# A change to a kernel

A Trainium2 kernel in raw Bass. Each change is traced through the code before it is run; then its result is given, and at the end why.

## The inputs

From the reference program:

~~~python
kernel_name = 'mk_seq_postln_d2_jaxref_r8_e1b290'
~~~

The reference program's inputs, by name, type and shape:

~~~text
L0_attn_x: float32 [2, 1024, 128]
L0_attn_w_qkv: float32 [384, 128]
L0_attn_b_qkv: float32 [384]
L0_attn_w_out: float32 [128, 128]
L0_attn_b_out: float32 [128]
L0_ffn_Wqkv: float32 [6, 128, 3072]
L0_ffn_q_scale: float32 [6, 64]
L0_ffn_k_scale: float32 [6, 64]
L0_ffn_Wo: float32 [6, 1024, 128]
L0_ffn_ln_g: float32 [6, 128]
L0_ffn_ln_b: float32 [6, 128]
L0_ffn_W1: float32 [6, 128, 682]
L0_ffn_b1: float32 [6, 682]
L0_ffn_W2: float32 [6, 341, 128]
L0_ffn_b2: float32 [6, 128]
L1_attn_bind_key: float32 [128]
L1_attn_unbind_key: float32 [128]
L1_attn_gate: float32 [1]
L1_attn_decay: float32 []
L1_ffn_router_w: float32 [8, 128]
L1_ffn_wg: float32 [8, 128, 512]
L1_ffn_wu: float32 [8, 128, 512]
L1_ffn_wd: float32 [8, 512, 128]
~~~

## The kernel

This version passes the check below. Parts that the changes do not touch are left out, as marked.

~~~python
import concourse.bass as bass
from concourse import mybir
from contextlib import ExitStack
import numpy as np
F32, BF16, I32 = mybir.dt.float32, mybir.dt.bfloat16, mybir.dt.int32
ALU, AF, AX = mybir.AluOpType, mybir.ActivationFunctionType, mybir.AxisListType
P = 128
B, SEQ, D = 2, 1024, 128
TB = SEQ // P
TILES = B * TB
DEPTH, HEADS, DH, WINDOW = 6, 16, 64, 32
INNER = HEADS * DH
# ... lines 13 to 18 left out
PARTS = 3
GH = 4
# ... lines 21 to 28 left out
def layernorm_all(nc, src, dst, scratch, label="ln"):
    ctx = ExitStack()
    with ctx:
        def sb(name, shape):
            return ctx.enter_context(nc.sbuf_tensor(name, shape, F32))
        mean, var, rstd, half = (sb(f"{label}_{n}", [P, TILES]) for n in ("mean", "var", "rstd", "half"))
# ... lines 35 to 38 left out
        def wide(t):
            return t[:, :].unsqueeze(2).broadcast_to([P, TILES, D])
        @block.vector
        def _(dve):
# ... lines 43 to 56 left out
        def _(act):
# ... lines 58 to 60 left out
        def _(pool):
            pool.wait_ge(step, 6)
            pool.tensor_tensor(rstd[:, :], var[:, :], half[:, :], ALU.pow).then_inc(rooted, 1)
def project_heads(nc, env, w, V):
    X, ident = env["X"], env["ident"]
    ctx = ExitStack()
    with ctx:
        def sb(name, shape, dt=F32):
            return ctx.enter_context(nc.sbuf_tensor(name, shape, dt))
        def sem(name):
            return ctx.enter_context(nc.semaphore(name))
# ... lines 72 to 90 left out
        def _(sp):
# ... lines 92 to 105 left out
            sp.dma_start(bv[:, :], bqkv[2 * D:3 * D].rearrange("(a n) -> a n", a=1).broadcast_to([P, D])).then_inc(loaded, 16)
# ... lines 107 to 115 left out
        def _(pe):
# ... lines 117 to 140 left out
        def _(act):
# ... lines 142 to 155 left out
        def _(dve):
# ... lines 157 to 179 left out
            for n in range(4):
                dve.wait_ge(v_ready, n + 1)
                dve.tensor_tensor(V[:, 4 * n:4 * n + 4, :], bank[n][:, :].rearrange("p (t n) -> p t n", t=4),
                                  bv[:, :].unsqueeze(1).broadcast_to([P, 4, D]), ALU.add).then_inc(v_kept, 1)
            dve.wait_ge(v_kept, 4)
def causal_attention(nc, env, w, V, O):
    identb, ident = env["identb"], env["ident"]
# ... lines 187 to 191 left out
    NS = GH * TB
    LEAD, MAX_AT, OUT_AT = NS + 12, 2, 21
    SLOTS_G, RING = 4, 8
    KROWS = STACK + PARTS
    ctx = ExitStack()
    with ctx:
        def sb(name, shape, dt=F32):
            return ctx.enter_context(nc.sbuf_tensor(name, shape, dt))
        def sem(name):
            return ctx.enter_context(nc.semaphore(name))
        QS = [sb(f"q_stack{r}", [P, GH, SEQ], BF16) for r in range(SLOTS_G)]
        KS = [sb(f"k_stack{r}", [P, GH, SEQ], BF16) for r in range(SLOTS_G)]
        cm = sb("causal_by_query", [P, 2, P], BF16)
        NM = sb("minus_max", [P, NS])
        NL = sb("max_left", [P, NS])
        NP = sb("max_parts", [P, PARTS * NS], BF16)
        MT = sb("max_rows", [PARTS * NS, P], BF16)
        PTr = [sb(f"probs_by_key{r}", [P, 512]) for r in range(RING)]
        Vs = [sb(f"v_group{r}", [P, TB, GH, 32]) for r in range(2)]
        OS = sb("out_rows", [P, SEQ])
        den = sb("denominator", [P, 2, TB * GH])
        S = [ctx.enter_context(nc.psum_tensor(f"pS{r}", [P, SEQ], F32)) for r in range(2)]
        ST = [ctx.enter_context(nc.psum_tensor(f"pT{r}", [P, 512], F32)) for r in range(2)]
        OT = [ctx.enter_context(nc.psum_tensor(f"pO{r}", [P, 512], F32)) for r in range(2)]
        ones_set = [sem("ones_set_v"), sem("ones_set_p")]
        v_cleared = sem("v_cleared")
        mask_in = sem("mask_in")
        stacks = [sem(f"stacks{r}") for r in range(SLOTS_G)]
        s_ready = sem("s_ready")
        s_free = sem("s_free")
        parts_done = sem("parts_done")
        rows_out = sem("rows_out")
        rows_in = sem("rows_in")
        v_copied = sem("v_copied")
        st_ready = sem("st_ready")
        exp_done = sem("exp_done")
        pv_done = sem("pv_done")
        o_kept = sem("o_kept")
        den_done = sem("den_done")
        block = ctx.enter_context(nc.Block())
        def ge(eng, sm, value):
            if value >= 1:
                eng.wait_ge(sm, value)
        def first_of(it):
            return 0 if it == 0 else NS if it == 1 else 2 * NS + 1 + (NS + 2) * (it - 2) if it <= GROUPS else first_of(GROUPS) + 2
        def rows_at(it, u):
            return first_of(it) + u + (it >= 1 and u > MAX_AT) + (it >= 2 and u > OUT_AT)
        def maxima_at(g):
            return first_of(g + 1) + (MAX_AT + 1 if g + 1 < GROUPS else 0)
        def output_at(g):
            it = g + 2
            return first_of(it) + (OUT_AT + 2 if it < GROUPS else 1 if it == GROUPS else 0)
        def chunks_by(it, u):
            return max(0, min(GROUPS * NT, (NS * it + u + 1 - LEAD) * NT // NS))
        NLD = 2 * PARTS * PARTS
        @block.sync
        def _(sp):
            def load_stacks(g):
                r0, c0, r = (g % 4) * (GH * AD), (g // 4) * SEQ, g % SLOTS_G
                sp.wait_ge(ones_set[r % 2], r // 2 + 1)
                ge(sp, st_ready, NT * (g - SLOTS_G + 1))
                for j in range(PARTS):
                    for k in range(PARTS):
                        at = (j * PARTS + k) * AD
                        sp.dma_start(QS[r][at:at + AD, :, :], w["stacked"][0, j, r0:r0 + GH * AD, c0:c0 + SEQ].rearrange("(h d) n -> d h n", d=AD))\
                            .then_inc(stacks[r], 16)
                        sp.dma_start(KS[r][at:at + AD, :, :], w["stacked"][1, k, r0:r0 + GH * AD, c0:c0 + SEQ].rearrange("(h d) n -> d h n", d=AD))\
                            .then_inc(stacks[r], 16)
            def load_maxima(g):
                sp.wait_ge(s_free, maxima_at(g) + 1)
                sp.dma_start(w["maxima"].rearrange("(r n) -> r n", n=P), MT[:, :]).then_inc(rows_out, 16)
                sp.wait_ge(rows_out, 16 * g + 16)
                sp.dma_start(QS[g % SLOTS_G][STACK:KROWS, :, :], w["maxima"].rearrange("(p h n) -> p h n", p=3, h=GH)).then_inc(rows_in, 16)
            sp.dma_start(cm[:, :, :], w["causal"]).then_inc(mask_in, 16)
            for g in range(SLOTS_G):
                load_stacks(g)
            for g in range(GROUPS):
                load_maxima(g)
                if g >= 1 and g - 1 + SLOTS_G < GROUPS:
                    load_stacks(g - 1 + SLOTS_G)
# ... lines 272 to 277 stand in the diff
                if u == 0:
                    pe.wait_ge(stacks[r], 16 * NLD * (g // SLOTS_G + 1))
                ge(pe, s_free, at - 1)
                n = (qt + 1) * P
                for c in range(0, n, 512):
                    pe.matmul(S[at % 2][:, c:min(n, c + 512)], QS[r][0:STACK, h, qt * P:n],
                              KS[r][0:STACK, h, c:min(n, c + 512)], start=True, stop=True, skip_group_check=True)
                pe.matmul(S[at % 2][:, n - P:n], identb[:, :], cm[:, 0, :], start=False, stop=True, skip_group_check=True)\
                    .then_inc(s_ready, 1)
            def turn_maxima(g):
                at = maxima_at(g)
                pe.wait_ge(parts_done, 4 * g + 4)
                pe.wait_ge(s_free, at - 1)
                pe.transpose(S[at % 2][0:PARTS * NS, 0:P // 2].bitcast(BF16), NP[:, :], identb[:, :]).then_inc(s_ready, 1)
            def turn_output(g):
                at = output_at(g)
                pe.wait_ge(o_kept, 2 * g + 2)
                pe.wait_ge(s_free, at - 1)
                for t in range(TB):
                    mm = pe.transpose(S[at % 2][:, t * P:(t + 1) * P], OS[:, t * P:(t + 1) * P], ident[:, :])
                mm.then_inc(s_ready, 1)
            def chunk(n):
                g, (kt, q0, q1), h = n // NT, QUADS[n % NT // GH], n % GH
                r = g % SLOTS_G
                if n % NT == 0:
                    pe.wait_ge(rows_in, 16 * g + 16)
                ge(pe, exp_done, n - 1)
                mm = pe.matmul(ST[n % 2][:, 0:q1 - q0], KS[r][0:KROWS, h, kt * P:(kt + 1) * P], QS[r][0:KROWS, h, q0:q1],
                               start=True, stop=True, skip_group_check=True)
                if q0 == kt * P:
                    mm = pe.matmul(ST[n % 2][:, 0:P], identb[:, :], cm[:, 1, :], start=False, stop=True, skip_group_check=True)
                mm.then_inc(st_ready, 1)
            def values(q):
                g, (kt, q0, q1) = q // NQ, QUADS[q % NQ]
                qc = q0 // 512
                if q % NQ == 0:
                    pe.wait_ge(v_copied, g + 1)
                    ge(pe, o_kept, 2 * g - 1)
                if q % NQ == 2:
                    ge(pe, o_kept, 2 * g)
                pe.wait_ge(exp_done, GH * q + GH)
                for h in range(GH):
                    mm = pe.matmul(OT[qc][32 * h:32 * h + 32, q0 - 512 * qc:q1 - 512 * qc], Vs[g % 2][:, kt, h, :],
# ... lines 321 to 332 stand in the diff
                        chunk(n)
                        if n % GH == 1 and n > GH:
                            values((n - GH - 1) // GH)
                    done = chunks_by(it, u)
                    if it == GROUPS + 1 and done == GROUPS * NT and chunks_by(it, u - 1) < done:
                        values(GROUPS * NQ - 1)
                    if 2 <= it and u == OUT_AT:
                        turn_output(it - 2)
        @block.scalar
        def _(act):
            def keep_output(g, qc):
                act.wait_ge(pv_done, NQ * g + (6 if qc == 0 else NQ))
                ge(act, s_ready, output_at(g - 1) + 1 if g else 0)
                act.activation(OS[:, 512 * qc:512 * qc + 512], OT[qc][:, :], AF.Copy).then_inc(o_kept, 1)
            for n in range(GROUPS * NT):
                kt, q0, q1 = QUADS[n % NT // GH]
                ge(act, pv_done, n // GH - 1 if n >= RING else 0)
                act.wait_ge(st_ready, n + 1)
                act.activation(PTr[n % RING][:, 0:q1 - q0], ST[n % 2][:, 0:q1 - q0], AF.Exp, scale=float(AD) ** -0.5).then_inc(exp_done, 1)
                if n % NT == 7 * GH + 3:
                    keep_output(n // NT, 0)
                if n % NT == GH + 3 and n > NT:
                    keep_output(n // NT - 1, 1)
            keep_output(GROUPS - 1, 1)
        @block.vector
        def _(dve):
            for r in (0, 2):
                dve.memset(KS[r][64:96, :, :], 1.0).then_inc(ones_set[0], 1)
            def largest(g, u):
                at = rows_at(g, u)
                dve.wait_ge(s_ready, at + 1)
                if u == 0:
                    ge(dve, parts_done, 4 * g)
                c = u // TB * TB + TURNS[u % TB]
                dve.tensor_reduce(NM[:, c:c + 1], S[at % 2][:, 0:(TURNS[u % TB] + 1) * P], AX.X, ALU.max, negate=True).then_inc(s_free, 1)
            def split_maxima(g):
                n = 4 * g
                if g:
                    dve.wait_ge(s_ready, maxima_at(g - 1) + 1)
                dve.wait_ge(s_free, rows_at(g, NS - 1) + 1)
                dve.tensor_copy(NP[:, 0:NS], NM[:, :]).then_inc(parts_done, 1)
                dve.wait_ge(parts_done, n + 1)
                dve.tensor_tensor(NL[:, :], NM[:, :], NP[:, 0:NS], ALU.subtract).then_inc(parts_done, 1)
                dve.wait_ge(parts_done, n + 2)
                dve.tensor_copy(NP[:, NS:2 * NS], NL[:, :]).then_inc(parts_done, 1)
                dve.wait_ge(parts_done, n + 3)
                dve.tensor_tensor(NP[:, 2 * NS:3 * NS], NL[:, :], NP[:, NS:2 * NS], ALU.subtract).then_inc(parts_done, 1)
            def keep_maxima(g):
                at = maxima_at(g)
                dve.wait_ge(s_ready, at + 1)
                ge(dve, rows_out, 16 * g)
                dve.tensor_copy(MT[:, :], S[at % 2][0:PARTS * NS, 0:P // 2].bitcast(BF16)).then_inc(s_free, 1)
            def divide(g):
                at = output_at(g)
                dve.wait_ge(s_ready, at + 1)
                o4 = S[at % 2][:, :].rearrange("p (t h d) -> p t h d", t=TB, h=GH)
                dn = [den[:, k, :].rearrange("p (t h) -> p t h", t=TB) for k in range(2)]
                if g:
                    dve.wait_ge(s_free, output_at(g - 1) + 1)
                dve.tensor_scalar(dn[0].unsqueeze(3), o4[:, :, :, AD:AD + 1], 1e-8, None, ALU.add).then_inc(den_done, 1)
                dve.wait_ge(den_done, 2 * g + 1)
                dve.reciprocal(dn[1], dn[0]).then_inc(den_done, 1)
                dve.wait_ge(den_done, 2 * g + 2)
                r0, c0 = (g // 4) * TB, (g % 4) * (GH * AD)
                dve.tensor_tensor(O[:, r0:r0 + TB, c0:c0 + GH * AD].rearrange("p t (h d) -> p t h d", h=GH), o4[:, :, :, 0:AD],
                                  dn[1].unsqueeze(3).broadcast_to([P, TB, GH, AD]), ALU.mult).then_inc(s_free, 1)
            for it in range(GROUPS + 2):
                if it == GROUPS:
                    keep_maxima(GROUPS - 1)
                for u in range(NS):
                    if it < GROUPS:
                        largest(it, u)
                    if 1 <= it < GROUPS and u == MAX_AT:
                        keep_maxima(it - 1)
                    if 2 <= it and u == OUT_AT:
                        divide(it - 2)
                if it < GROUPS:
                    split_maxima(it)
            dve.wait_ge(s_free, output_at(GROUPS - 1) + 1)
        @block.gpsimd
        def _(pool):
# ... lines 414 to 427 left out
def project_out(nc, env, w, O, Z):
    X, ident = env["X"], env["ident"]
    ctx = ExitStack()
    with ctx:
        def sb(name, shape, dt=F32):
            return ctx.enter_context(nc.sbuf_tensor(name, shape, dt))
        def sem(name):
            return ctx.enter_context(nc.semaphore(name))
# ... lines 436 to 444 left out
        def _(sp):
            sp.dma_start(wo[:, :], w["a_w_out"]).then_inc(loaded, 16)
            sp.dma_start(bo[:, :], w["a_b_out"].rearrange("(a n) -> a n", a=1).broadcast_to([P, D])).then_inc(loaded, 16)
        @block.tensor
        def _(pe):
# ... lines 450 to 462 left out
        def _(act):
# ... lines 464 to 469 left out
        def _(dve):
            dve.wait_ge(loaded, 32)
            dve.tensor_tensor(X[:, :, :], X[:, :, :], bo[:, :].unsqueeze(1).broadcast_to([P, TILES, D]), ALU.add).then_inc(xb, 1)
# ... lines 473 to 501 left out
def window_layers(nc, env, w):
# ... lines 503 to 505 left out
    X, ident, identb = env["X"], env["ident"], env["identb"]
# ... lines 507 to 516 left out
    with ctx:
        def sb(name, shape, dt=F32):
            return ctx.enter_context(nc.sbuf_tensor(name, shape, dt))
# ... lines 520 to 525 left out
        def banks(name):
            return [ctx.enter_context(nc.psum_tensor(f"{name}{r}", [P, 512], F32)) for r in range(2)]
# ... lines 528 to 597 left out
        def load_layer(sp, l):
# ... lines 599 to 602 left out
            for j, (src, h) in enumerate((("q_scale", 0), ("q_scale", 1), ("k_scale", 0), ("k_scale", 1))):
                s = o + SC_AT + j * DH
                if h == 0:
                    sp.dma_start(W[:, s:s + DH], w[src][l:l + 1, :].broadcast_to([P, DH])).then_inc(done, 16)
                else:
                    sp.dma_start(W[:, s:s + 32], w[src][l:l + 1, 32:64].broadcast_to([P, 32])).then_inc(done, 16)
                    sp.dma_start(W[:, s + 32:s + 64], w[src][l:l + 1, 0:32].broadcast_to([P, 32])).then_inc(done, 16)
# ... lines 610 to 626 left out
        def _(sp):
# ... lines 628 to 645 left out
        def pe_body(pe, r):
# ... lines 647 to 660 left out
            def T(c, p, k):
# ... lines 662 to 665 left out
                for j in range(4):
                    mm = pe.matmul(C[c % 2][:, j * P:(j + 1) * P], qk(s, c)[:, j * P:(j + 1) * P], ident[:, :],
                                   start=(j == 0), stop=True, is_transpose=True, skip_group_check=True)
                mm.then_inc(t_ready[c], 1)
            def S(u, p, k):
# ... lines 671 to 675 left out
                for hp in range(4):
                    for wi in range(4):
                        j, wp = wi % 2, wi // 2
                        o = s % 2 * P + 32 * wi
                        mm = pe.matmul(C[u][64 * j:64 * j + 64, hp * P + 64 * wp:hp * P + 64 * wp + 64],
                                       qT[:, 4 * u + hp, wi, :, :], KT[:, 4 * u + hp, o:o + 64],
                                       start=False, stop=True, skip_group_check=True)
# ... lines 683 to 692 left out
            def PV(u, p, k):
# ... lines 694 to 698 left out
                for hp in range(4):
                    out = Db[u][:, hp * P:(hp + 1) * P].rearrange("p (w j q) -> p j w q", w=2, j=2)
                    for j in range(2):
                        for b in range(2):
                            h = 8 * u + 2 * hp + b
                            mm = pe.matmul(out[64 * b:64 * b + 64, j], (Vs, Vn)[j][s % 3][:, h * DH:(h + 1) * DH],
                                           PTz[:, 4 * u + hp, 2 * j + b, :, :], start=True, stop=True, skip_group_check=True)
# ... lines 706 to 729 left out
            def hidden(p, at1, ready):
                for f, n in FFC:
                    o = F[0][0:n, f * 2 * P:(f + 1) * 2 * P] if f < 2 else F[1][0:n, 0:2 * P]
                    mm = pe.matmul(o, slot(tile(p, 0), at1 + f * P, n), xnTm[:, :], start=True, stop=True, skip_group_check=True)
# ... lines 734 to 828 left out
        def _(pe):
# ... lines 830 to 843 left out
        def act_body(act, r):
# ... lines 845 to 882 left out
            def mk(u, p, k):
# ... lines 884 to 887 left out
                act.activation(C[u][:, :].rearrange("p (h k) -> p h k", h=4), mask[:, s % TB, :].unsqueeze(1).broadcast_to([P, 4, P]),
# ... lines 889 to 971 left out
        def _(act):
# ... lines 973 to 986 left out
        def dve_body(dve, r):
            def rot(c, p, k):
# ... lines 989 to 996 left out
                dve.tensor_tensor(t1[c % 2][:, :].rearrange("p (h g d) -> p h g d", g=2, d=32), a,
                                  tabl[s % 2][:, j].unsqueeze(1).broadcast_to([P, 8, 2, 32]), ALU.mult)
                dve.tensor_tensor(t2[c % 2][:, :].rearrange("p (h g d) -> p h g d", g=2, d=32), a[:, :, ::-1, :],
                                  tabl[s % 2][:, j + 1].unsqueeze(1).broadcast_to([P, 8, 2, 32]), ALU.mult).then_inc(rotated[c], 1)
# ... lines 1001 to 1009 left out
            def nw(p):
# ... lines 1011 to 1020 left out
                for it in range(3):
# ... lines 1022 to 1026 left out
                    if it == 2:
                        for c in range(4):
                            ge(dve, scaled[c], 2 * (p - 1))
                    dve.scalar_tensor_tensor(y if it < 2 else rn[p % 2][:, :], z, 1.5, y, ALU.add, ALU.mult)\
                        .then_inc(newton_step if it < 2 else rn_done, 1)
# ... lines 1032 to 1039 left out
            def sub(u, p, k):
# ... lines 1041 to 1045 left out
                dve.tensor_tensor(E[s % 3][:, 8 * u:8 * u + 8, :], C[u][:, :].rearrange("p (h k) -> p h k", k=64),
                                  top[:, u, :].unsqueeze(2).broadcast_to([P, 8, 64]), ALU.subtract).then_inc(subbed[u], 1)
# ... lines 1048 to 1153 left out
        def _(dve):
# ... lines 1155 to 1165 left out
        def pool_body(pool, r):
# ... lines 1167 to 1182 left out
            def sc(c, p, k):
# ... lines 1184 to 1190 left out
                pool.tensor_tensor(v, v, rn[p % 2][:, o:o + 8].unsqueeze(2).broadcast_to([P, 8, DH]), ALU.mult).then_inc(scaled[c], 1)
            def norm(p, k):
# ... lines 1193 to 1196 left out
                pool.tensor_tensor(E[s % 3][:, :, :], E[s % 3][:, :, :], ri[k][:, :].unsqueeze(2).broadcast_to([P, 16, 64]), ALU.mult)\
# ... lines 1198 to 1226 left out
        def _(pool):
# ... lines 1228 to 1239 left out
def residual_and_memory(nc, env, w):
# ... lines 1241 to 1244 left out
    with ctx:
        def sb(name, shape, dt=F32):
            return ctx.enter_context(nc.sbuf_tensor(name, shape, dt))
        def sem(name):
            return ctx.enter_context(nc.semaphore(name))
# ... lines 1250 to 1272 left out
        def _(sp):
            for n in range(CH):
                sp.dma_start(T[:, chunk(n), :], w["aside"][:, chunk(n), :]).then_inc(aside_in[n], 16)
            for k, key in enumerate(("bind", "unbind")):
                rows = w["circulant"][k].rearrange("(p n) -> p n", n=2 * D + 1)
                for half_row in range(2):
                    sp.dma_start(rows[:, half_row * D:(half_row + 1) * D],
                                 w[key].rearrange("(a n) -> a n", a=1).broadcast_to([P, D])).then_inc(spread, 16)
            sp.dma_start(gate[:, :], w["gate"].rearrange("(a n) -> a n", a=1).broadcast_to([P, 1])).then_inc(gate_in, 16)
            sp.dma_start(dcy[:, 0:1], w["decay"].rearrange("(a n) -> a n", a=1).broadcast_to([P, 1])).then_inc(gate_in, 16)
# ... lines 1283 to 1287 left out
        def _(pe):
# ... lines 1289 to 1314 left out
        def _(act):
# ... lines 1316 to 1343 left out
        def _(pool):
# ... lines 1345 to 1360 left out
        def _(dve):
# ... lines 1362 to 1373 left out
            def scan(n):
# ... lines 1375 to 1378 left out
                dve.tensor_tensor_scan(holo[:, first:first + CT * P], dcy[:, 5:6].broadcast_to([P, CT * P]), bank[n][:, :],
# ... lines 1380 to 1446 left out
def routed_experts(nc, env, w, Z):
# ... lines 1448 to 1454 left out
    with ctx:
        def sb(name, shape, dt=F32):
            return ctx.enter_context(nc.sbuf_tensor(name, shape, dt))
        def sem(name):
            return ctx.enter_context(nc.semaphore(name))
# ... lines 1460 to 1520 left out
        def _(sp):
# ... lines 1522 to 1551 left out
        def _(pe):
# ... lines 1553 to 1602 left out
            def down(e):
# ... lines 1604 to 1606 left out
                for col, row, k, first in CHUNKS[e % 2]:
                    for f in range(FC):
                        mm = pe.matmul(Y[e % 2][row:row + k, col:col + D], hT[e % 2][:, f, first:first + k], WD[:, e, f, :],
                                       start=(f == 0), stop=(f == FC - 1), skip_group_check=True)
# ... lines 1611 to 1622 left out
        def _(act):
# ... lines 1624 to 1672 left out
        def _(pool):
# ... lines 1674 to 1700 left out
        def _(dve):
# ... lines 1702 to 1706 left out
            def wide(v):
                return v.unsqueeze(2).broadcast_to([P, TILES, EX])
# ... lines 1709 to 1734 left out
            link(dve.tensor_tensor(both[:, :, :, :], oh[:, :, :, :], wt[:, :, :].unsqueeze(3).broadcast_to([P, TOPK, TILES, EX]), ALU.mult))
# ... lines 1736 to 1744 left out
            for i in range(BIT_STEPS):
                T, nxt = acc[i % 2], acc[(i + 1) % 2]
                dve.tensor_tensor(cand[:, :].bitcast(I32), bits[:, i, :], T[:, 0:1].bitcast(I32).broadcast_to([P, 3]), ALU.bitwise_or)\
# ... lines 1748 to 1761 left out
            for k in range(2):
                dve.tensor_tensor_scan(along[:, k, :], unit[:, 0:1].broadcast_to([P, P]), over[:, k, :], 0.0, ALU.mult, ALU.add).then_inc(chain, 1)
# ... lines 1764 to 1774 left out
            slot_value = bank[0][:, 0:P].rearrange("p (t e) -> p t e", e=EX).unsqueeze(1).broadcast_to([P, TOPK, TILES, EX])
# ... lines 1776 to 1779 left out
            numbers = cst[:, HIGH_AT:HIGH_AT + SLOT_TILES].unsqueeze(1).broadcast_to([P, PICKS, SLOT_TILES])
            dve.tensor_tensor(eqH[:, :, :], high2[:, :].unsqueeze(2).broadcast_to([P, PICKS, SLOT_TILES]), numbers, ALU.is_equal)\
                .then_inc(eq_done, 1)
            link(dve.scalar_tensor_tensor(low1[:, :], high2[:, :], -float(P), V[:, :], ALU.mult, ALU.add))
            for c in range(0, PICKS, 8):
                dve.tensor_tensor(hotL[:, c:c + 8, :], count_tab[:, 0, :].unsqueeze(1).broadcast_to([P, 8, P]),
                                  low1[:, c:c + 8].unsqueeze(2).broadcast_to([P, 8, P]), ALU.is_equal).then_inc(hot_done, 1)
                if c == 0:
                    dve.wait_ge(eq_done, 1)
                    dve.tensor_tensor(hotR[:, :, 1, :], eqH[:, :, :],
                                      cst[:, PICK_AT:PICK_AT + PICKS].unsqueeze(2).broadcast_to([P, PICKS, SLOT_TILES]), ALU.mult)\
# ... lines 1791 to 1801 left out
            def summed(b):
# ... lines 1803 to 1805 left out
                dve.tensor_tensor(pair, pair, wt[:, :, t0:t1].rearrange("p k t -> p t k").unsqueeze(3).broadcast_to([P, t1 - t0, TOPK, D]), ALU.mult)\
# ... lines 1807 to 1824 left out
def load_tokens(nc, w, X, ident, identb):
    ctx = ExitStack()
    with ctx:
# ... lines 1828 to 1831 left out
        def _(sp):
# ... lines 1833 to 1836 left out
        def _(dve):
            dve.wait_ge(loaded, 32)
            dve.tensor_copy(identb[:, :], ident[:, :]).then_inc(cast, 1)
            dve.wait_ge(cast, 1)
def set_aside(nc, w, X):
    ctx = ExitStack()
    with ctx:
# ... lines 1844 to 1846 left out
        def _(sp):
            sp.dma_start(w["aside"], X[:, :, :]).then_inc(copied, 16)
            sp.wait_ge(copied, 16)
def program(nc, w):
# ... lines 1851 to 1856 left out
    with ctx:
        def tokens(scope, name):
            return scope.enter_context(nc.sbuf_tensor(name, [P, TILES, D], F32))
        X = tokens(ctx, "tokens")
        ident = ctx.enter_context(nc.sbuf_tensor("ident", [P, P], F32))
        identb = ctx.enter_context(nc.sbuf_tensor("ident_bf16", [P, P], BF16))
        env = {"X": X, "ident": ident, "identb": identb}
        load_tokens(nc, w, X, ident, identb)
# ... lines 1865 to 1906 left out
~~~

## The check

Each version is built for the chip and then run in the instruction-level simulator with its race detector on. The run must end, and the outputs must be finite and agree with the reference within bounds. A version can fail by a data race, a semaphore race, a deadlock, NaN or inf, wrong values, a read of memory that it has not written, or a refusal by the build. The simulator fills memory that was never written with NaN and refuses most reads of bytes that still belong to an earlier tile. The race detector takes semaphore waits and drains, with what follows from them, as order. Queue order serves between TensorE's matmuls and transposes, except in the row-tile case below; on another engine it does not order a compute instruction's write after an earlier compute instruction's read, whatever the distance. It also counts as data races, when nothing orders them, two engines on one PSUM bank and 32-partition quadrant, reads included; two matmuls from different row tiles of one tiling mode into one bank and quadrant; and two Pool instructions in which different Q7 cores both read or both write the same 16 partitions, the cores being counted from each operand's start partition. A wait on an engine's compute instruction covers its earlier compute instructions. Most reads of SBUF or PSUM bytes last written under another tensor's name are refused, padding included.

## Change 1, to the kernel above

~~~diff
--- before.py
+++ after.py
@@ -272,6 +272,9 @@
         @block.tensor
         def _(pe):
             pe.wait_ge(mask_in, 16)
+            def filler(n):
+                for _ in range(n):
+                    pe.matmul(ST[1][:, 0:2 * P], identb[:, :], cm[:, :, :], start=True, stop=True, skip_group_check=True)
             def row_block(g, u):
                 h, qt = u // TB, TURNS[u % TB]
                 at, r = rows_at(g, u), g % SLOTS_G
@@ -321,12 +324,16 @@
                                    PTr[(GH * q + h) % RING][:, 0:q1 - q0], start=(kt == 0), stop=True, skip_group_check=True)
                 mm.then_inc(pv_done, 1)
             done = 0
+            pe.wait_ge(stacks[0], 16 * (NLD * 2 // 3))
+            filler(40)
             for it in range(GROUPS + 2):
                 if it == GROUPS:
                     turn_maxima(GROUPS - 1)
                 for u in range(NS):
                     if it < GROUPS:
                         row_block(it, u)
+                        if NS * it + u + 1 < LEAD:
+                            filler(4)
                     if 1 <= it < GROUPS and u == MAX_AT:
                         turn_maxima(it - 1)
                     for n in range(done, chunks_by(it, u)):
~~~

### Trace

1. Hunk 1 adds `filler(n)`, which issues n matmuls into `ST[1][:, 0:2 * P]` with stationary `identb` and moving `cm[:, :, :]` and gives no increment. Hunk 2 adds `pe.wait_ge(stacks[0], 16 * (NLD * 2 // 3))` and `filler(40)` before the main loop, and `filler(4)` after `row_block` while `NS * it + u + 1 < LEAD`.

2. Operands of the filler. `identb` is [128,128] BF16 and `cm` is [128,2,128] BF16, both in SBUF. The output is 256 fp32 columns, 1024 bytes, within the one 2 KiB bank of `ST[1]`. Contraction is 128 rows and M is 128. The moving operand names 256 elements per partition and the output names 256. The one is 3-D and the other 2-D; the printed lines do not show whether the builder compares shapes or counts. A small doubt stays there.

3. Who writes the filler's inputs? `cm` arrives by `sp.dma_start(cm[:, :, :], w["causal"]).then_inc(mask_in, 16)`. PE has `pe.wait_ge(mask_in, 16)` in front of everything, and only that DMA increments it, so 16 is its full count. `identb` is cast in `load_tokens`, which ends with `dve.wait_ge(cast, 1)`, and the existing mask matmul already reads it on PE in this block. Both inputs are written.

4. Does a filler meet ACT in the bank of `ST[1]`? NS = GH * TB = 4 * 8 = 32 and LEAD = 44. Fillers follow u = 0..31 at it = 0 (1 to 32, below 44), then u = 0..10 at it = 1 (33 to 43). At u = 11 the sum is 44 and the fillers stop. `chunks_by(1, 11)` is (44 - 44) * NT // 32 = 0, and earlier values are clamped to 0 by `max(0, ...)`. The first chunk thus comes at u = 12 or later. ACT reads `ST[n % 2]` only after `st_ready` reaches n + 1, which `chunk` alone raises. No reader touches `ST[1]` while fillers run.

5. Does filler data leak into chunk 1? Its matmul has `start=True`, which clears the bank's written bits over its quadrants and overwrites 0:q1-q0. The mask matmul then adds inside columns just written, and ACT reads exactly 0:q1-q0. PE matmuls complete in program order per the Trainium skill's TensorE page. Values stay unchanged.

6. `row_block` and `turn_maxima` write `S`, in other banks, so adding fillers changes none of their conditions. At it = 1, u = 2 a `filler(4)` stands before `turn_maxima(0)`; it waits on nothing and increments nothing, so `s_ready` counts stay right.

7. The new wait. NLD = 2 * PARTS * PARTS = 18, so 18 * 2 // 3 = 12 and the threshold is 192. `load_stacks(0)` issues 18 DMAs in the j, k loops, each `.then_inc(stacks[r], 16)` with r = 0, total 288. SP first waits only on `ones_set[0]` at 1; `ge(sp, st_ready, NT * (0 - 4 + 1))` is negative and emits nothing. Between the 18 DMAs SP waits for nothing, so all may be in flight together.

8. Can it hang? 192 is below 288, and the `ones_set` writers do not depend on PE. The wait is met eventually, and g = 0's later wait for 16 * 18 * 1 = 288 is met too.

9. Which increments meet 192? Is it the first twelve DMAs? The Trainium skill's DMA page says completion is not FIFO per issuing engine, and that with DMAs sharing one semaphore a later one's early engine completions can fill the count. So 192 can be made of 12 whole completions out of any 18, or of partial ones from all. Different increments can meet this wait, and nothing orders the remaining six DMAs' increments against it.

10. Does it matter that fillers read none of the stacks? For data, no: `row_block(0, 0)` still waits for 288 before reading `QS[0]` and `KS[0]`. But the semaphore condition concerns the wait itself. The older waits on `stacks` take whole rounds: 288 for g = 0..3, and the g = 4 loads start only after `st_ready` reaches NT, which follows the 288 wait. `rows_out` has one DMA in flight at a time. The 192 wait is the only printed one on `stacks` falling inside a batch.

11. Weighing: bank use, data order, values and progress all close. What stands is the wait for 192 among eighteen unordered completions on `stacks[0]`, present on every schedule, and met before any new matmul runs. The shape doubt of step 2 ranks below it. The forecast is a semaphore race at the wait before `filler(40)`.

Verdict before the run: it fails with a semaphore race (chance of passing: 17 in 100).

### Result

The version failed with a semaphore race.

~~~text
SemaphoreRace: PE (I-603) waits for semaphore $119 stacks0 >= 192, which can be met by SP (I-412) (incremented it to 16), SP (I-413) (incremented it to 32), SP (I-414) (incremented it to 48), SP (I-415) (incremented it to 64), SP (I-416) (incremented it to 80), SP (I-417) (incremented it to 96), SP (I-418) (incremented it to 112), SP (I-419) (incremented it to 128), SP (I-420) (incremented it to 144), SP (I-421) (incremented it to 160), SP (I-422) (incremented it to 176), SP (I-423) (incremented it to 192) and also by SP (I-417) (incremented it to 96), SP (I-418) (incremented it to 112), SP (I-419) (incremented it to 128), SP (I-420) (incremented it to 144), SP (I-421) (incremented it to 160), SP (I-422) (incremented it to 176), SP (I-423) (incremented it to 192), SP (I-424) (incremented it to 208), SP (I-425) (incremented it to 224), SP (I-426) (incremented it to 240), SP (I-427) (incre
~~~

## Trying a fix

Step 9 found it: PE (I-603) waits for `stacks0` at 192, while SP (I-412) to (I-423) and (I-417) to (I-427) and beyond, where the message is cut, can each supply the count. The first twelve loads need their own semaphore, which keeps all eighteen loads in flight.

~~~diff
--- before.py
+++ after.py
@@ -218,4 +218,5 @@
         mask_in = sem("mask_in")
         stacks = [sem(f"stacks{r}") for r in range(SLOTS_G)]
+        stacks_head = sem("stacks_head")
         s_ready = sem("s_ready")
         s_free = sem("s_free")
@@ -254,8 +255,9 @@
                     for k in range(PARTS):
                         at = (j * PARTS + k) * AD
+                        landed = stacks_head if g == 0 and j < 2 else stacks[r]
                         sp.dma_start(QS[r][at:at + AD, :, :], w["stacked"][0, j, r0:r0 + GH * AD, c0:c0 + SEQ].rearrange("(h d) n -> d h n", d=AD))\
-                            .then_inc(stacks[r], 16)
+                            .then_inc(landed, 16)
                         sp.dma_start(KS[r][at:at + AD, :, :], w["stacked"][1, k, r0:r0 + GH * AD, c0:c0 + SEQ].rearrange("(h d) n -> d h n", d=AD))\
-                            .then_inc(stacks[r], 16)
+                            .then_inc(landed, 16)
             def load_maxima(g):
                 sp.wait_ge(s_free, maxima_at(g) + 1)
@@ -280,5 +282,5 @@
                 at, r = rows_at(g, u), g % SLOTS_G
                 if u == 0:
-                    pe.wait_ge(stacks[r], 16 * NLD * (g // SLOTS_G + 1))
+                    pe.wait_ge(stacks[r], 16 * (NLD * (g // SLOTS_G + 1) - (NLD * 2 // 3 if r == 0 else 0)))
                 ge(pe, s_free, at - 1)
                 n = (qt + 1) * P
@@ -325,5 +327,5 @@
                 mm.then_inc(pv_done, 1)
             done = 0
-            pe.wait_ge(stacks[0], 16 * (NLD * 2 // 3))
+            pe.wait_ge(stacks_head, 16 * (NLD * 2 // 3))
             filler(40)
             for it in range(GROUPS + 2):
~~~

`stacks_head` receives only the twelve increments of j = 0 and 1, total 192, so its wait counts all of them. On `stacks[0]`, group 0 leaves six, total 96, and group 4 raises it to 384; both match the new thresholds. PE passes both waits before reading. The risk is a left-out wait on `stacks[0]`, perhaps in the Pool body, that expects 288, or another fault hidden behind the first message. Both look unlikely. Chance of passing: 88 in 100.

The patched version passed the check.

The pass confirms the new counts: 192 on `stacks_head`, then 96 and 384 on `stacks[0]`. It also rules out the feared left-out wait for 288. The patch cures the fault, adds no wait between loads and keeps the early fillers. "need their own semaphore" is too strong: an SP wait for 192 after the twelfth load would also order the other six increments, at the cost of that overlap. The patched version was not run on a chip.

## Why change 1 failed

The rule that decides the case is the check's: where several DMAs in flight share a semaphore, an increment that a wait does not count must be ordered after the wait or after the increments that it counted. The other six loads of group 0 were ordered after neither. Before the change, `row_block` waited on `stacks[0]` only for the whole batch of 288, so no increment of that batch was left uncounted.

By the code, a chip would not get wrong data from the failing version. An early or late pass at 192 only shifts when the fillers start, the columns of `ST[1]` that ACT reads are first overwritten by a `start=True` chunk, and the 288 wait still guards the real reads. The chip case is not run.

The trace in hindsight. The forecast was right. Step 9 decided it, on the count of step 7. Step 10 rightly separated data safety from the wait itself. Recounted, these hold: 44 as the sum at it = 1, u = 11; 0 chunks there (the clamp acts only on the negative values before it); and 288 for the full batch.

Step 3's claim that only one DMA raises `mask_in` rests partly on left-out lines of the Pool block. The shape doubt of step 2 is settled for the build: each version is built before it is run, and the failing version got as far as the race detector. The freedom from bank conflicts in step 4 is supported by the pass of the patched version, which keeps the fillers in `ST[1]` under the same `LEAD` condition.

To carry over. When a change adds a wait on a semaphore that several DMAs in flight share, compare its threshold with the whole batch's total. A value inside the batch is a semaphore race unless the increments left uncounted are ordered after the wait or after the increments that it counted. This holds even where the instructions behind the wait read none of the data that the DMAs bring.
